# A change to a kernel

A Trainium2 kernel in Tile for eight cores. Each change is traced through the code before it is run; then its result is given, and at the end why.

## The inputs

From the reference program:

~~~python
kernel_name = 'mk_adaln_ffn_d1_seqx_r4_00b0e8'
~~~

The reference program's inputs, by name, type and shape, before any split over the cores:

~~~text
x: bfloat16 [32, 64, 1024]
cond_128: bfloat16 [32, 128]
fside_S_0: bfloat16 [64]
L0_cond_weight: bfloat16 [64, 16, 9]
L0_cond_c_weight: bfloat16 [64, 128]
L0_ffn_W: bfloat16 [1024, 1024]
L0_ffn_b: bfloat16 [1024]
L0_ffn_A: bfloat16 [4, 8, 1024]
L0_ffn_Bm: bfloat16 [4, 1024, 8]
L0_ffn_Wr: bfloat16 [4, 1024]
~~~

## The kernel

This version passes the check below.

~~~python
import numpy as np
import ml_dtypes
import concourse.bass as bass
from concourse import mybir
from concourse.libnrt import (
    PhysicalAddress,
    get_dma_mask_from_physical,
    logical_to_physical_core_id,
)
BF = mybir.dt.bfloat16
F32 = mybir.dt.float32
ACTF = mybir.ActivationFunctionType
ALU = mybir.AluOpType
AX = mybir.AxisListType
POOL = mybir.EngineType.Pool
SP = mybir.EngineType.SP
L = 1024
LB = 1032
GROUPS = [list(range(8))]
NARM = 256
CW = 256
def input_shard_spec():
    pair = ("core_a", "core_b")
    every = ("core_a", "core_b", "hbm")
    return {
        "x": (pair, None, None),
        "cond_128": (every, None),
        "L0_ffn_W": ("hbm", None),
        "L0_ffn_b": ("hbm",),
        "L0_ffn_Bm": (None, "hbm", None),
    }
def route(arm, rank):
    dst = logical_to_physical_core_id(
        arm.logical - arm.logical % 8 + rank, arm.node_id_4, trn_type="TRN2")
    pa = PhysicalAddress.from_phys(dst)
    return dict(pid=pa.pnc, routing_id=pa.rid,
                dma_engine_mask=get_dma_mask_from_physical(arm.pa.phys, dst))
def kernel(tc, ins, outs):
    with tc.manual_schedule():
        build(tc, ins, outs)
def build(tc, ins, outs):
    nc = tc.nc
    x, cond, side = ins["x"], ins["cond_128"], ins["fside_S_0"]
    cw, ccw = ins["L0_cond_weight"], ins["L0_cond_c_weight"]
    W, b, A, Bm, Wr = (ins["L0_ffn_" + k] for k in ("W", "b", "A", "Bm", "Wr"))
    out = outs[0]
    consts = np.eye(128, dtype=np.float32)
    ctab = nc.inline_tensor(consts.astype(ml_dtypes.bfloat16), name="ctab")
    with tc.tile_pool(name="sb", bufs=1) as sb, \
            tc.tile_pool(name="ps", bufs=1, space=bass.MemoryType.PSUM) as ps:
        cst = sb.tile([128, 128], BF, name="cst")
        wn = sb.tile([64, 144], BF, name="wn")
        xs = [sb.tile([128, 2, LB], BF, name=f"xs{t}") for t in range(2)]
        xr = [sb.tile([128, 2, 512], BF, name=f"xr{s}") for s in range(2)]
        sm = sb.tile([68, 128], BF, name="sm")
        srow = sb.tile([1, 64], BF, name="srow")
        ones = sb.tile([128, 128], BF, name="ones")
        ga_n = sb.tile([36, L], BF, name="ga_n")
        b_n = sb.tile([128, 4, 4, 8], BF, name="b_n")
        b_p = sb.tile([128, 4, 4, 8], BF, name="b_p")
        bt = sb.tile([128, 512], BF, name="bt")
        wnat = [sb.tile([128, L], BF, name=f"wnat{i}") for i in range(4)]
        WT = sb.tile([128, 8, 36 + 512], BF, name="WT")
        wz = sb.tile([128, 256], BF, name="wz")
        wd = sb.tile([64, 10, 16, 2], BF, name="wd")
        prp = [sb.tile([128, 128], BF, name=f"prp{i}") for i in range(4)]
        yT = [sb.tile([128, 8, 2, 2, 32], BF, name=f"yT{t}") for t in range(2)]
        yS = [sb.tile([128, 8, 128], BF, name=f"yS{t}") for t in range(2)]
        recv = [sb.tile([128, 8, CW], BF, name=f"rv{k}") for k in range(8)]
        nc.scalar.dma_start(out=wn[:], in_=cw.rearrange("o c k -> o (c k)"))
        nc.scalar.preload_act_table(ACTF.Exp)
        nc.gpsimd.dma_start(out=cst[:], in_=ctab[:, :])
        for t in range(2):
            flat = xs[t][:].rearrange("p n l -> p (n l)")
            for lo, hi in ((0, 4), (1027, LB + 4), (LB + 1027, 2 * LB)):
                nc.vector.memset(flat[:, lo:hi], 0.0)
        nc.vector.memset(wz[:], 0.0)
        nc.gpsimd.dma_start(out=sm[0:64, :], in_=ccw[:, :])
        nc.gpsimd.dma_start(out=sm[64:68, :], in_=cond[:, :])
        nc.vector.memset(ones[:], 1.0)
        nc.vector.memset(wd[:, 0, :, 0], 0.0)
        nc.vector.memset(wd[:, 9, :, 1], 0.0)
        nc.vector.memset(bt[:], 0.0)
        for i in range(4):
            nc.vector.memset(prp[i][:, 32:128], 0.0)
            nc.vector.memset(prp[i][:, 32:33], 1.0)
        def load_w(eng, i):
            eng.dma_start(out=wnat[i][:], in_=W[i * 128:(i + 1) * 128, :])
        def load_r(eng, h, s):
            g = h ^ s
            eng.dma_start(
                out=xr[s][:],
                in_=x[4 * g:4 * g + 4, :, h * 512:(h + 1) * 512]
                .rearrange("(t n) c l -> (n c) t l", t=2))
        def load_x(h, t, n):
            src = x[4 * h + 2 * t + n]
            nc.sync.dma_start(
                out=xs[t][:, n, 4:1027],
                in_=bass.AP(tensor=src.tensor, offset=src.offset,
                            ap=[[L, 64], [1, 2], [1, L - 1]]))
        for arm in tc.SwitchCoreId([SP], n=NARM):
            h = arm.logical % 2
            load_x(h, 0, 0)
            nc.sync.dma_start(out=srow[0:1, :], in_=side.rearrange("(a c) -> a c", a=1))
            nc.sync.dma_start(out=ga_n[32:36, :], in_=Wr[:, :])
            load_x(h, 0, 1)
            load_w(nc.sync, 0)
            load_w(nc.sync, 1)
            load_w(nc.sync, 2)
            load_w(nc.sync, 3)
            load_r(nc.sync, h, 0)
        nc.gpsimd.dma_start(out=ga_n[0:32, :], in_=A.rearrange("e r i -> (e r) i"))
        nc.gpsimd.dma_start(out=b_n[:], in_=Bm.rearrange("e (p j) r -> p e j r", j=4))
        with tc.collective(
            replica_groups=GROUPS, sems=14,
            shared_outs=[t_[:] for t_ in (*yS, *recv)],
        ) as cc:
            nc.gpsimd.dma_start(out=bt[32:33, :], in_=b.rearrange("(a c) -> a c", a=1))
            ident = cst[:, 0:128]
            def warm(n):
                misc = ps.tile([128, 256], F32, name="misc", tag="bank", bufs=8)
                for i in range(n):
                    nc.tensor.matmul(misc[:], wz[:, 0:128], wz[:], start=True, stop=True)
            warm(11)
            wv = wn[:].rearrange("o (c k) -> o k c", k=9)
            nc.vector.tensor_copy(wd[:, 1:10, :, 0], wv)
            nc.vector.tensor_copy(wd[:, 0:9, :, 1], wv)
            pw = [ps.tile([128, 5, 16], F32, name=f"pw{i}", tag="bank", bufs=8) for i in range(2)]
            for d in range(10):
                for q in range(4):
                    nc.tensor.matmul(
                        pw[d % 2][32 * q:32 * q + 32, d // 2, :],
                        wd[:, d].rearrange("o c s -> o (c s)"),
                        cst[0:64, 16 * q:16 * q + 16], start=True, stop=True)
            t2 = sb.tile([128, 6, 4, 16], BF, name="t2")
            def toeplitz(r):
                m0 = r // 2
                dst = t2[:, m0:m0 + 5, r, :]
                if r % 2 == 0:
                    nc.vector.tensor_copy(dst, pw[1][:])
                else:
                    nc.scalar.copy(dst, pw[0][:])
            smT = sb.tile([128, 68], BF, name="smT")
            beta = sb.tile([128, 4, 64], BF, name="beta")
            pb = ps.tile([128, 4, 64], F32, name="pb", tag="bank", bufs=8)
            def context():
                nc.tensor.matmul(
                    pb[:], ones[0:1, :], srow[:].unsqueeze(1).to_broadcast([1, 4, 64]),
                    start=True, stop=False, skip_group_check=True)
                pm = ps.tile([128, 68], BF, name="pm", tag="bank", bufs=8)
                nc.tensor.transpose(pm[:], sm[:], cst[0:68, 0:68])
                nc.vector.tensor_copy(smT[:], pm[:])
            def bias():
                for n in range(4):
                    nc.tensor.matmul(
                        pb[:, n, :], smT[:, 64 + n:65 + n].to_broadcast([128, 128]), smT[:, 0:64],
                        start=False, stop=True, skip_group_check=True)
                for t in range(2):
                    nc.vector.tensor_scalar_mul(
                        beta[:, 2 * t:2 * t + 2], pb[:, 2 * t:2 * t + 2], 1.0 / 32)
            prT = [sb.tile([128, 128], BF, name=f"prT{i}") for i in range(4)]
            def conv_half(t, hh):
                pc = [ps.tile([128, 4, 2, 16], F32, name=f"pc{q}", tag="bank", bufs=8)
                      for q in range(4)]
                rows = [slice(32 * q, 32 * q + 32) for q in range(4)]
                for n in range(2):
                    for m in (1, 2, 3, 4, 0, 5):
                        for q, row in enumerate(rows):
                            r0, r1 = (0, 2) if m == 0 else (2, 4) if m == 5 else (0, 4)
                            o = 512 * hh + 2 * m
                            nc.tensor.matmul(
                                pc[q][:, r0:r1, n, :], xs[t][row, n, o:o + 509:4],
                                t2[row, m, r0:r1, :],
                                start=(n == 0 and m == 1), stop=False, skip_group_check=True)
                for q, row in enumerate(rows):
                    nc.tensor.matmul(
                        pc[q][:], ones[row, :],
                        beta[row, 2 * t:2 * t + 2, 16 * q:16 * q + 16].unsqueeze(1)
                        .to_broadcast([32, 4, 2, 16]),
                        start=False, stop=True, skip_group_check=True)
                return pc
            def conv_evac(t, hh, pc):
                for q in range(4):
                    copy = nc.scalar.copy if q % 2 else nc.vector.tensor_copy
                    g = 16 * (q % 2)
                    copy(yT[t][:, 4 * hh:4 * hh + 4, :, q // 2, g:g + 16], pc[q][:])
            def pos(kt):
                o = 512 * (kt // 4) + kt % 4
                return slice(o, o + 509, 4)
            def wtrans(ot):
                halves = []
                for i in range(2):
                    pt = ps.tile([128, 4, 128], BF, name="ptw", tag="bank", bufs=8)
                    for kt in range(4):
                        nc.tensor.transpose(pt[:, kt, :], wnat[ot][:, pos(4 * i + kt)], ident)
                    halves.append(pt)
                return halves
            def wcopy(ot, i, pt, engine):
                dst = WT[:, 4 * i:4 * i + 4, 36 + 128 * ot:164 + 128 * ot]
                if engine is nc.scalar:
                    nc.scalar.copy(dst, pt[:])
                else:
                    nc.vector.tensor_copy(dst, pt[:])
            def router_weights():
                pg = ps.tile([128, 8, 36], BF, name="pga", tag="bank", bufs=8)
                for kt in range(8):
                    nc.tensor.transpose(pg[:, kt, :], ga_n[:, pos(kt)], cst[0:36, 0:36])
                nc.scalar.copy(WT[:, :, 0:36], pg[:])
            def lora_transpose():
                pbt = ps.tile([128, 128], BF, name="pbt", tag="bank", bufs=8)
                nc.tensor.transpose(pbt[:], b_p[:].rearrange("p j e r -> p (j e r)"), ident)
                return pbt
            def lora_copy(pbt):
                btv = bt[0:32, :].rearrange("k (p j) -> k j p", j=4)
                for j in range(4):
                    nc.scalar.activation(btv[:, j], pbt[32 * j:32 * j + 32, :], ACTF.Copy, scale=2.0)
            def ycol(tl, kt):
                t = tl // 2
                return yS[t][:, kt, :] if tl % 2 else yT[t][:, kt].rearrange("p n g c -> p (n g c)")
            def logits(tl):
                pg = ps.tile([128, 36], F32, name="pg", tag="bank", bufs=8)
                for kt in range(8):
                    nc.tensor.matmul(
                        pg[:], ycol(tl, kt), WT[:, kt, 0:36], start=(kt == 0), stop=(kt == 7))
                return pg
            def gates(tl, pg):
                nmx = sb.tile([128, 1], F32, name=f"nmx{tl}")
                nc.vector.tensor_reduce(
                    out=nmx[:], in_=pg[:, 32:36], axis=AX.X, op=ALU.max, negate=True)
                ex = sb.tile([128, 4], F32, name=f"ex{tl}")
                sme = sb.tile([128, 1], F32, name=f"sme{tl}")
                nc.scalar.activation(ex[:], pg[:, 32:36], ACTF.Exp, bias=nmx[:], accum_out=sme[:])
                return ex, sme
            def gates_rs(tl, pg, ex, sme):
                rs = sb.tile([128, 1], F32, name=f"rs{tl}")
                nc.vector.reciprocal(rs[:], sme[:])
                return tl, pg, ex, rs
            def gates_mul(tl, pg, ex, rs):
                nc.vector.scalar_tensor_tensor(
                    out=prp[tl][:, 0:32].rearrange("p (e r) -> p e r", e=4),
                    in0=pg[:, 0:32].rearrange("p (e r) -> p e r", e=4), scalar=rs[:],
                    in1=ex[:].unsqueeze(2).to_broadcast([128, 4, 8]), op0=ALU.mult, op1=ALU.mult)
            def gates_end(*g):
                gates_mul(*gates_rs(*g))
            def ptrans(tl, copy=nc.vector.tensor_copy):
                ppt = ps.tile([128, 128], BF, name="ppt", tag="bank", bufs=8)
                nc.tensor.transpose(ppt[:], prp[tl][:], ident)
                copy(prT[tl][:], ppt[:])
            acc = {}
            def base(k, between={}, split=False):
                tl, c = k % 4, k // 4
                po = ps.tile([128, CW], F32, name="po", tag="bank", bufs=8)
                w = CW // 2 if split else CW
                for i in range(8 * CW // w):
                    if i in between:
                        between[i]()
                    j, kt = i // 8 * w, i % 8
                    nc.tensor.matmul(
                        po[:, j:j + w], ycol(tl, kt),
                        WT[:, kt, 36 + c * CW + j:36 + c * CW + j + w],
                        start=(i == 0), stop=False, skip_group_check=True)
                acc[k] = po[:]
            def fin(k):
                tl, c = k % 4, k // 4
                po = acc.pop(k)
                sl = slice(c * CW, (c + 1) * CW)
                nc.tensor.matmul(po, prT[tl][:], bt[:, sl], start=False, stop=True,
                                 skip_group_check=True)
                nc.vector.tensor_tensor(
                    out=recv[k][:, 0, :], in0=po, in1=xr[tl % 2][:, tl // 2, sl], op=ALU.add)
            ov = out.rearrange("(p g t n) c l -> (n c) p g t l", g=2, t=2, n=2)
            def store(k, p0, p1):
                tl, c = k % 4, k // 4
                for h in range(2):
                    o = h * 512 + c * CW
                    nc.sync.dma_start(
                        out=ov[:, p0:p1, h ^ (tl % 2), tl // 2, o:o + CW],
                        in_=recv[k][:, 2 * p0 + h:2 * p1:2, :])
            late = {0: 10, 1: 11, 5: 12, 2: 13}
            def gather(arm, k):
                rank = arm.logical % 8
                if rank:
                    cc.remote_dma(
                        recv[k][:, rank, :], recv[k][:, 0, :],
                        remote_sem=cc.sems[late[k] if k in late and rank >= 4 else 2 + k],
                        **route(arm, 0))
                elif k in late:
                    cc.wait_inc(cc.sems[2 + k], 48, acquire=[recv[k][:, 1:4, :]])
                    store(k, 0, 2)
                    cc.wait_inc(cc.sems[late[k]], 32, acquire=[recv[k][:, 4:8, :]])
                    store(k, 2, 4)
                else:
                    cc.wait_inc(cc.sems[2 + k], 80, acquire=[recv[k][:, 1:8, :]])
                    store(k, 0, 4)
            def swap(arm, t):
                cc.remote_dma(
                    yS[t][:], yT[t][:].rearrange("p k n g c -> p k (n g c)"),
                    remote_sem=cc.sems[t], **route(arm, arm.logical % 8 ^ 1))
            def gathers(engines, ks, t=None, after=None):
                for arm in tc.SwitchCoreId(engines, n=NARM):
                    for k in ks:
                        gather(arm, k)
                        if k == after:
                            swap(arm, t)
                if t is not None:
                    cc.wait_inc(cc.sems[t], 16, acquire=[yS[t][:]])
            for r in (0, 2, 1, 3):
                toeplitz(r)
            context()
            warm(2)
            bias()
            warm(3)
            conv_evac(0, 0, conv_half(0, 0))
            router_weights()
            conv_evac(0, 1, conv_half(0, 1))
            nc.vector.memset(xs[1][:, :, 4:5], 0.0)
            for arm in tc.SwitchCoreId([SP], n=NARM):
                h = arm.logical % 2
                for n in range(2):
                    load_x(h, 1, n)
                load_r(nc.sync, h, 1)
            for arm in tc.SwitchCoreId([POOL], n=NARM):
                if arm.logical % 8 == 0:
                    cc.wait_entry_barrier(synchronizes=[])
                swap(arm, 0)
            cc.wait_inc(cc.sems[0], 16, acquire=[yS[0][:]])
            w0 = wtrans(0)
            nc.gpsimd.tensor_copy(b_p[:], b_n[:].rearrange("p e j r -> p j e r"))
            wcopy(0, 0, w0[0], nc.scalar)
            wcopy(0, 1, w0[1], nc.vector)
            w1 = wtrans(1)
            wcopy(1, 0, w1[0], nc.scalar)
            pg = logits(0)
            pbt = lora_transpose()
            wcopy(1, 1, w1[1], nc.vector)
            g = gates(0, pg)
            w2 = wtrans(2)
            wcopy(2, 0, w2[0], nc.scalar)
            lora_copy(pbt)
            gates_end(0, pg, *g)
            wcopy(2, 1, w2[1], nc.vector)
            base(0)
            ptrans(0)
            w3 = wtrans(3)
            wcopy(3, 0, w3[0], nc.vector)
            wcopy(3, 1, w3[1], nc.scalar)
            fin(0)
            g = {}
            def route_start(tl):
                pg = logits(tl)
                g[tl] = (tl, pg, *gates(tl, pg))
            base(4, {8: lambda: route_start(1)}, split=True)
            gates_end(*g[1])
            fin(4)
            h0 = conv_half(1, 0)
            ptrans(1, nc.scalar.copy)
            conv_evac(1, 0, h0)
            base(1)
            fin(1)
            conv_evac(1, 1, conv_half(1, 1))
            gathers([POOL, SP], [0, 4, 1], 1, 1)
            base(5, {5: lambda: route_start(2)})
            g2 = gates_rs(*g[2])
            fin(5)
            gates_mul(*g2)
            base(2, {6: lambda: ptrans(2, nc.scalar.copy)})
            base(6, {1: lambda: fin(2), 2: lambda: route_start(3)})
            gates_end(*g[3])
            fin(6)
            base(3, {6: lambda: ptrans(3, nc.scalar.copy)})
            fin(3)
            base(7)
            fin(7)
            gathers([POOL, SP], [5, 2, 6, 3, 7])
~~~

## The check

Each version is built for the chip and then run in the instruction-level simulator with its race detector on. The run must end, and the outputs must be finite and agree with the reference within bounds. A version can fail by a data race, a semaphore race, a deadlock, NaN or inf, wrong values, a read of memory that it has not written, or a refusal by the build. The simulator fills memory that was never written with NaN and refuses most reads of bytes that still belong to an earlier tile. Tile gives a tile its slot at its first write; tiles of one tag take their slots in the order in which the code first writes them, while other ready work may be reordered; a deadlock over slots is found when the kernel is built.

## Change 1, to the kernel above

~~~diff
--- before.py
+++ after.py
@@ -112,7 +112,7 @@
         nc.gpsimd.dma_start(out=ga_n[0:32, :], in_=A.rearrange("e r i -> (e r) i"))
         nc.gpsimd.dma_start(out=b_n[:], in_=Bm.rearrange("e (p j) r -> p e j r", j=4))
         with tc.collective(
-            replica_groups=GROUPS, sems=14,
+            replica_groups=GROUPS, sems=15,
             shared_outs=[t_[:] for t_ in (*yS, *recv)],
         ) as cc:
             nc.gpsimd.dma_start(out=bt[32:33, :], in_=b.rearrange("(a c) -> a c", a=1))
@@ -283,6 +283,7 @@
                     cc.remote_dma(
                         recv[k][:, rank, :], recv[k][:, 0, :],
                         remote_sem=cc.sems[late[k] if k in late and rank >= 4 else 2 + k],
+                        local_sem=cc.sems[14],
                         **route(arm, 0))
                 elif k in late:
                     cc.wait_inc(cc.sems[2 + k], 48, acquire=[recv[k][:, 1:4, :]])
@@ -295,13 +296,16 @@
             def swap(arm, t):
                 cc.remote_dma(
                     yS[t][:], yT[t][:].rearrange("p k n g c -> p k (n g c)"),
-                    remote_sem=cc.sems[t], **route(arm, arm.logical % 8 ^ 1))
+                    remote_sem=cc.sems[t], local_sem=cc.sems[14], **route(arm, arm.logical % 8 ^ 1))
             def gathers(engines, ks, t=None, after=None):
                 for arm in tc.SwitchCoreId(engines, n=NARM):
                     for k in ks:
                         gather(arm, k)
                         if k == after:
                             swap(arm, t)
+                    if t is None:
+                        sent = (32, 160, 96)[(arm.logical % 8 > 0) + (arm.logical % 8 >= 4)]
+                        cc.wait_inc(cc.sems[14], sent, block_collective=True)
                 if t is not None:
                     cc.wait_inc(cc.sems[t], 16, acquire=[yS[t][:]])
             for r in (0, 2, 1, 3):
~~~

### Trace

1. Hunks in order.
 (a) `sems=14` becomes `sems=15`, so `cc.sems[14]` exists.
 (b) Each gather send of ranks 1 to 7 gains `local_sem=cc.sems[14]`.
 (c) Each swap send gains the same `local_sem`.
 (d) `gathers`, when `t is None`, gains a wait on `cc.sems[14]` for 32, 160 or 96 by rank, with `block_collective=True`. No tile, PSUM bank, pool tag or shape changes.

2. Index range. The old semaphore uses are `cc.sems[t]` for t = 0, 1, then `2 + k` for k = 0..7 (2 to 9), then `late` values 10 to 13. Index 14 is new, unshared with any of them, and valid for a size of 15. Against the 256 semaphores per NeuronCore that the Trainium skill's big-picture page gives, of which some are reserved, one more is a small step. Only the gather and swap sends name index 14 as their `local_sem`.

3. Which sends does each core make? Swap 0 stands in the POOL switch, on every rank. Swap 1 is reached in `gathers([POOL, SP], [0, 4, 1], 1, 1)` when `k == after`, at k = 1, on every rank. That is two swaps per core. Gathers: the first call does k = 0, 4, 1, the second 5, 2, 6, 3, 7, so eight sends on ranks 1 to 7. Rank 0 takes the wait branches and sends none.

4. The selector. Rank 0: 0 + 0, so 32. Ranks 1 to 3: 1 + 0, so 160. Ranks 4 to 7: 1 + 1, so 96. With 16 per send, ranks 4 to 7 would reach 2*16 + 8*16 = 160, and a wait for 96 could then be met by various subsets of the sends. Is 96 a fault?

5. The size of an increment is fixed by the passing waits. For late k, rank 0 waits 48 for slots 1:4, three senders, so 16 each. It waits 32 for slots 4:8, four senders, so 8 each. For other k it waits 80 = 3*16 + 4*8. So a send from ranks 4 to 7 to rank 0 counts 8. `route` gives a `dma_engine_mask` that depends on source and destination, which fits fewer engines there. A swap goes to rank ^ 1 and its wait is 16.

6. The sums again with those sizes. Rank 0: 2*16 = 32. Ranks 1 to 3: 32 + 8*16 = 160. Ranks 4 to 7: 32 + 8*8 = 96. All three constants equal the whole total, provided the local side counts as the remote side does. The printed lines do not show how `local_sem` counts, but a per-engine count under the same mask gives exactly these numbers. The suspicion of step 4 is answered by `(32, 160, 96)`.

7. Shared semaphore. The DMA page warns that DMAs in flight on one semaphore can meet an intermediate wait with mixed increments. Here there is one wait on index 14, and it asks for the full sum; no partial subset reaches it. The first `gathers` call has `t=1`, so `if t is None` is false and no earlier wait on index 14 is made.

8. Placement. The wait is inside the arm and after the loop over `ks`, so on each rank it follows every send in program order: swap 0, swap 1 and all eight gathers. Could it hang? A send from rank r needs `fin(k)` or conv output, which needs the peer's swap; no peer waits on index 14 before issuing its sends. Rank 0 waits for its stores' data first and then for 32 already due from its swaps. No cycle forms.

9. Memory. The sources `recv[k][:, 0, :]` and `yT[t]` are written by `fin` and `conv_evac` as before, and neither is rewritten after its send. The wait has no `acquire` list and adds no read or write. Rank 0's `store` calls lie before the wait in the arm and keep their own waits.

10. Builder side. `local_sem` and `block_collective` are builder keywords whose handling is not printed, nor is which of POOL and SP takes the wait. `wait_inc` is already used inside the same kind of arm in `gather`, with rank-dependent presence, so arm-dependent waits occur already. The verdict cannot rest on the unseen part.

11. Weighing. The riskiest new item is the wait for 96 on ranks 4 to 7; it closes with `cc.wait_inc(cc.sems[late[k]], 32, ...)` over four senders, which shows 8 per send. The remaining doubt is a local count different from the remote one, which would give a semaphore race or a hang. The forecast is a pass.

Verdict before the run: it passes the check (chance of passing: 77 in 100).

### Result

The version passed the check.

## Why change 1 passed

A near version deadlocked:

~~~text
concourse.bass_interp.DeadlockException: Deadlock detected!
 Core 4 deadlocked waiting for Sem105 (collective_4_88), sem=0 is_ge 48 in instruction I-18695
 Core 4 deadlocked waiting for Sem97 (barrier_Pool_Activation_PE_DVE_SP_release), sem=0 is_ge 1 in instruction I-16206
~~~

From that version to this one:

~~~diff
--- before.py
+++ after.py
@@ -305,8 +305,6 @@
                             swap(arm, t)
                     if t is None:
-                        if arm.logical % 8:
-                            cc.wait_inc(cc.sems[14], 160, block_collective=True)
-                        else:
-                            cc.wait_inc(cc.sems[14], 32, block_collective=True)
+                        sent = (32, 160, 96)[(arm.logical % 8 > 0) + (arm.logical % 8 >= 4)]
+                        cc.wait_inc(cc.sems[14], sent, block_collective=True)
                 if t is not None:
                     cc.wait_inc(cc.sems[t], 16, acquire=[yS[t][:]])
~~~

The place where this could most easily break is the count awaited on `cc.sems[14]`. Every core makes two swaps of 16, and ranks 1 to 7 also make eight gather sends. In passing code, rank 0 waits 48 for three senders (16 each) and 32 for the four ranks 4 to 7 (8 each). If the local side counts alike, the totals are 32 on rank 0, 32 + 128 = 160 on ranks 1 to 3, and 32 + 64 = 96 on ranks 4 to 7. `sent = (32, 160, 96)[...]` names exactly these.

The near version differs only in giving ranks 4 to 7 a wait for 160 as well, 64 more than their sends supply. By the settled behaviour of `cc.wait_inc`, `block_collective=True` makes it an executed Pool wait, so it can never end.

The message shows an effect of that hold, not the wait for 160 itself. Core 4 waits with `sem=0 is_ge 48`, and 48 is the count that rank 0's arm announces on `cc.sems[2 + k]` for a late k. Every announced count is waited for at the end of the kernel, and on the other ranks the join after the arms makes it up, so a Pool that never reaches the join would leave it at 0. Core 4's other wait, a barrier release that includes Pool, agrees with an engine that never arrives. Which slot Sem105 is, the message does not print; the count of 48 fits the slot of a late k, not slot 14.

On a chip. No chip run of this version is shown, and a pass in the simulator leaves that open.

The trace in hindsight. The forecast was right. Steps 5 and 6 decided it: 8 per gather send from ranks 4 to 7 gives 96. Step 6 let the local count follow the remote one, which was a guess; the pass, beside the near version's deadlock at 160, supports it.

Step 8 has three false statements. "on each rank it follows every send in program order: swap 0, swap 1 and all eight gathers" fails on rank 0, which sends no gather, as step 3 says. "Rank 0 waits for its stores' data first" is also wrong: plain `cc.wait_inc` executes nothing and holds no engine, so inside the arm only the `store` reads wait for those counts, while the wait for 32 runs on Pool. The third is that every send needs the peer's swap: swap 0 and `fin(0)` use only this core's `yT[0]`, and no read of `yS` stands before them. Step 10 left open which engine takes it; with `block_collective=True` it is Pool.

To carry over. When a wait is added for the local completion of `cc.remote_dma` sends, which count under the same mask on both sides, add up the increments per rank, taking each route's size per send from waits already in the code. With `block_collective=True`, a total above what that rank's sends supply holds Pool for ever.
